# A change to a kernel

A Trainium2 kernel in raw Bass. Each change is traced through the code before it is run; then its result is given, and at the end why.

## The inputs

From the reference program:

~~~python
kernel_name = 'mk_early_fusion_d1_tok_img1024_r4_64d3b9'
~~~

The reference program's inputs, by name, type and shape:

~~~text
x: float32 [8, 512, 256, 4]
txt: float32 [8, 77, 256]
L0_tok_weight: float32 [256, 4]
L0_tok_weighted_sum: float32 [256, 256]
L0_attn_in_proj_weight: float32 [768, 256]
L0_attn_in_proj_bias: float32 [768]
L0_attn_logit_scale: float32 [16, 1, 1]
L0_attn_head_scale: float32 [16, 1, 1]
L0_attn_out_w: float32 [256, 256]
L0_attn_out_b: float32 [256]
L0_ffn_gamma1: float32 [256]
L0_ffn_Wq: float32 [256, 256]
L0_ffn_bq: float32 [256]
L0_ffn_Wdown: float32 [256, 64]
L0_ffn_bdown: float32 [64]
L0_ffn_Wup: float32 [64, 512]
L0_ffn_bup: float32 [512]
L0_ffn_Wo: float32 [256, 256]
L0_ffn_bo: float32 [256]
L0_ffn_gamma2: float32 [256]
L0_ffn_Wg: float32 [256, 8]
L0_ffn_bg: float32 [8]
L0_ffn_We: float32 [8, 256, 256]
~~~

## The kernel

This version passes the check below. Parts that the changes do not touch are left out, as marked.

~~~python
import concourse.bass as bass
from concourse import mybir
from contextlib import ExitStack
F32 = mybir.dt.float32
BF16 = mybir.dt.bfloat16
F16 = mybir.dt.float16
U32 = mybir.dt.uint32
I32 = mybir.dt.int32
ALU = mybir.AluOpType
ACT = mybir.ActivationFunctionType
AX = mybir.AxisListType
P = 128
B = 8
N_IMG, N_TXT = 512, 77
D = 256
KC = D // P
H, HD = 16, 16
FX = D * 4
XC = FX // P
IMG_TILES = N_IMG * B // P
TOKENS = (N_IMG + N_TXT) * B
TILES = -(-TOKENS // P)
TAIL = TOKENS - (TILES - 1) * P
LAT = 64
E = 8
BIG = float(2 ** 120)
RSQRT_MAGIC = 0x5F3759DF
LN_EPS, RMS_EPS = 1e-5, 1e-6
MEAN, RS, NM, RR = range(4)
XB = 6
XT = 3
MIX = 4
HEAD = range(TILES - 2, TILES + 1)
AHEAD = 4
WS = 256.0
NBIAS = 3 * D + D + D + D + E
BC = -(-NBIAS // P)
def wait(eng, sem, value):
    if not isinstance(value, int) or value > 0:
        eng.wait_ge(sem, value)
def settle(eng, sem):
    eng.wait_ge(sem, 1)
def tiles_in_order(eng, body, back, ahead, unroll=2, last_ahead=None, start=None, then=None):
    first = -(-(back + 1) // unroll) * unroll
    turns = (TILES - (last_ahead or ahead) - first) // unroll
    for i in range(-ahead if start is None else start, first):
        body(i, i % unroll)
    with eng.Fori(first // unroll, first // unroll + turns) as g:
        for p in range(unroll):
            body(g * unroll + p, p)
    for i in range(first + unroll * turns, TILES + back):
        body(i, i % unroll)
        if then:
            then(i)
def in_tail(head, i):
    if i in HEAD:
        turn = i - HEAD[-1] - 1
        head(turn, turn % 2)
def real(i, k):
    return not isinstance(i, int) or 0 <= i + k < TILES
def build(nc, x, txt, wst_in, w_rep, in_w, logit, head, out_w, g1, wq, wd, bd, wu, bu, bv, bo, bq,
          wo, g2, wg, we, biases, bscale_c, ident_c, amask_c, fmask_c, out):
    with ExitStack() as ctx, ExitStack() as phase1:
        def sb(name, shape, dt=F32, stack=ctx):
            return stack.enter_context(nc.sbuf_tensor(name, shape, dt))
        def halves(name, shape):
            return sb(name + "_h", shape, F16), sb(name + "_l", shape, F16)
        def sem(name):
            return ctx.enter_context(nc.semaphore(name))
# ... lines 70 to 72 left out
        inw_h, inw_l = halves("inw", [P, KC, 3 * D])
# ... lines 74 to 86 left out
        brow = sb("brow", [3, P * BC], BF16)
        ones3 = sb("ones3", [3, P], BF16)
        am = sb("am", [4, P + 512], BF16)
        fm = sb("fm", [2, P + 512], BF16)
# ... lines 91 to 97 left out
        vaug = [sb(f"vaug{p}", [P, H, HD + 1]) for p in range(3)]
        lat = sb("lat", [LAT + 1, P])
        lat_h, lat_l = halves("lat", [LAT + 1, P])
        qraw = sb("qraw", [P, D])
        qpad = sb("qpad", [P, H, 32])
        v48 = [sb(f"v48_{p}", [P, 16, 48]) for p in range(2)]
        def sb1(name, shape, dt=F32):
            return sb(name, shape, dt, phase1)
        def halves1(name, shape):
            return sb1(name + "_h", shape, F16), sb1(name + "_l", shape, F16)
        wst = sb1("wst", [P, 2, D])
        wrep = sb1("wrep", [P, 4, D])
        tokw = sb1("tokw", [P, XC, D])
# ... lines 111 to 129 left out
        xbuf = [sb1(f"xbuf{b}", [P, XC, P]) for b in range(XB)]
        x_t = [halves1(f"x_t{b}", [P, XC, P]) for b in range(XT)]
        st1 = sb1("st1", [P, TILES, 6])
        warm = sb1("warm", [P, 1])
        bv_s = sb1("bv_s", [P, KC])
        bank = [ctx.enter_context(nc.psum_tensor(f"bank{n}", [P, 512], F32)) for n in range(8)]
        def product(dst, a_h, a_l, b_h, b_l, chunks, start=True, stop=True):
            for c in range(chunks):
                nc.tensor.matmul(dst, a_h(c), b_h(c), start=start and c == 0, stop=False)
                nc.tensor.matmul(dst, a_h(c), b_l(c), start=False, stop=False)
                last = nc.tensor.matmul(dst, a_l(c), b_h(c), start=False, stop=stop and c == chunks - 1)
            return last
        def rows_times(dst, t_h, t_l, w_h, w_l, bias=None):
            last = product(dst, lambda c: t_h[:, c, :], lambda c: t_l[:, c, :], w_h, w_l, KC, stop=bias is None)
            if bias is not None:
                last = nc.tensor.matmul(dst, ones3[:, :], brow[:, bias], start=False, stop=True)
            return last
        wa_in, wf_in, we_in, b_in, tokw_in, c_in, txt_in, txt_zero = (
            sem(n) for n in ("wa_in", "wf_in", "we_in", "b_in", "tokw_in", "c_in", "txt_in", "txt_zero"))
        x_in = [sem(f"x_in{b}") for b in range(XB)]
# ... lines 150 to 159 left out
        def coefficients(pool, lo, hi):
# ... lines 161 to 167 left out
            nc.gpsimd.tensor_tensor(rs, rs, ln_eps[:, :].to_broadcast([P, hi - lo]), ALU.add)
            nc.gpsimd.tensor_scalar(nm, mean, -1.0, None, ALU.mult).then_inc(veps_ready, 1)
            pool.wait_ge(veps_ready, n)
            nc.gpsimd.tensor_tensor(rs, rs, neghalf[:, lo:hi], ALU.pow).then_inc(rs_ready, 1)
# ... lines 172 to 186 left out
        WU_AT, TXT_AT, BIAS_AT = 19, 5, 13
        with nc.Block() as block:
            @block.sync
            def _(sp):
                sp.dma_start(wst[:, :, :], wst_in).then_inc(tokw_in, 16)
                sp.dma_start(wrep[:, :, :], w_rep.unsqueeze(0).to_broadcast([P, 4 * D])).then_inc(tokw_in, 16)
                def tile(i):
                    if i >= XB:
                        sp.wait_ge(lo_ready, i - XB + 1)
                    sp.dma_start(xbuf[i % XB][:, :, :], x[i * P:(i + 1) * P, :]).then_inc(x_in[i % XB], 16)
                def load(sem_in, *items):
                    for dst, src in items:
                        sp.dma_start(dst, src).then_inc(sem_in, 16)
                for i in range(4):
                    tile(i)
                full = TILES - 1 - IMG_TILES
                sp.wait_ge(txt_zero, 1)
                load(txt_in, (h_all[:, IMG_TILES:TILES - 1, :], txt[0:full * P, :].rearrange("(n p) f -> p n f", p=P)),
                     (h_all[0:TAIL, TILES - 1, :], txt[full * P:full * P + TAIL, :]))
                for i in range(4, IMG_TILES):
                    tile(i)
                    if i == 5:
                        load(wa_in, (inw[:, :, :], in_w.rearrange("(c p) n -> p c n", p=P)),
                             (outw[:, :, :], out_w.rearrange("(c p) n -> p c n", p=P)), (headw[:, :], head))
                    if i == 7:
                        load(b_in, (bv_s[:, :], bv), (bo_s[:, :], bo.unsqueeze(0).to_broadcast([P, D])),
                             (bq_s[:, :], bq.unsqueeze(0).to_broadcast([P, D])), (bias_f[:, :], biases),
                             (bias_s[:, :], bscale_c), (ls[:, :], logit.unsqueeze(0).to_broadcast([P, H])))
                    if i == 9:
                        load(wf_in, (wq_s[:, :, :], wq.rearrange("(c p) n -> p c n", p=P)),
                             (wd_s[:, :, :], wd.rearrange("(c p) n -> p c n", p=P)), (wu_s[0:LAT, :], wu),
                             (wu_s[LAT:LAT + 1, :], bu.unsqueeze(0)), (g1_s[:, :], g1), (g2_s[:, :], g2))
                    if i == 10:
                        load(wf_in, (wo_s[:, :, :], wo.rearrange("(c p) n -> p c n", p=P)),
                             (wg_s[:, :, :], wg.rearrange("(c p) n -> p c n", p=P)), (bd_s[:, :], bd.unsqueeze(1)))
                    if i == 11:
                        load(c_in, (ident[:, :], ident_c), (am_f[:, :], amask_c), (fm_f[:, :], fmask_c))
                    if 12 <= i < 20 and i % 2 == 0:
                        c, k = (i - 12) // 4, (i - 12) // 2 % 2
                        load(we_in, (we_s[:, c, 4 * k:4 * k + 4, :],
                                     we[4 * k:4 * k + 4, c * P:(c + 1) * P, :].rearrange("e p f -> p e f")))
                sp.wait_ge(parts_ready, 3)
                for k in range(3):
                    sp.dma_start(brow[k:k + 1, :], bias_p[k][:, :]).then_inc(brow_in, 16)
                sp.wait_ge(brow_in, 16 * 3)
            @block.scalar
            def _(act):
                act.wait_ge(consts_ready, 1)
                nc.scalar.activation(warm[:, :], ln_eps[:, :], ACT.Copy)
                def high(i):
                    act.wait_ge(x_in[i % XB], 16 * (i // XB + 1))
                    if i >= XT:
                        act.wait_ge(mix_done, i - XT + 1)
                    nc.scalar.activation(x_t[i % XT][0][:, :, :], xbuf[i % XB][:, :, :], ACT.Copy).then_inc(hi_ready, 1)
                def keep(i):
                    act.wait_ge(mix_done, i + 1)
                    nc.scalar.activation(h_all[:, i, :], bank[i % MIX][:, 0:D], ACT.Copy, scale=1.0 / WS).then_inc(h_ready, 1)
                def piece(n):
                    w, w_h, _, of, c, part = pieces[n]
                    if n == 0:
                        act.wait_ge(wa_in, 16 * 3)
                        act.wait_ge(gains_ready, 1)
                    if n == attn_pieces:
                        act.wait_ge(wf_in, 16 * 9)
                        act.wait_ge(gains_ready, 2)
                    if n == ffn_pieces:
                        act.wait_ge(we_in, 16 * 4)
                    nc.scalar.activation(w_h[:, c, part], w[:, c, part], ACT.Identity,
                                         scale=gain[of][:, c:c + 1]).then_inc(w_hi, 1)
                high(0)
                for d in range(4):
                    act.wait_ge(tokw_f, d + 1)
                    nc.scalar.activation(tokw_h[:, 2 * d:2 * d + 2, :], tokw[:, 2 * d:2 * d + 2, :], ACT.Copy).then_inc(tokw_hi, 1)
                for i in range(1, IMG_TILES):
                    high(i)
                    if i >= XT:
                        keep(i - XT)
                    for n in due.get(i, ()):
                        piece(n)
                    if i == WU_AT:
                        nc.scalar.activation(wu_h[:, :], wu_s[:, :], ACT.Copy).then_inc(w_hi, 1)
                for i in range(IMG_TILES - XT, IMG_TILES):
                    keep(i)
            @block.gpsimd
            def _(pool):
                nc.gpsimd.memset(h_all[96:128, TILES - 1, :], 0.0).then_inc(txt_zero, 1)
                pool.wait_ge(txt_zero, 1)
                nc.gpsimd.memset(neghalf[:, :], -0.5)
                nc.gpsimd.memset(onehalf[:, :], 1.5)
                nc.gpsimd.memset(ln_eps[:, :], LN_EPS)
                nc.gpsimd.memset(rms_eps[:, :], RMS_EPS)
                nc.gpsimd.memset(gain["one"][:, :], WS)
                nc.gpsimd.memset(ones3[:, :], 1.0)
                nc.gpsimd.memset(kpad[:, :, :, :], 0.0)
                nc.gpsimd.memset(qpad[:, :, :], 0.0)
                for p in range(3):
                    nc.gpsimd.memset(vaug[p][:, :, HD:HD + 1], 1.0)
                for p in range(2):
                    nc.gpsimd.memset(v48[p][:, :, 33:48], 0.0)
                    last = nc.gpsimd.memset(v48[p][:, :, 32:33], 1.0)
                last.then_inc(consts_ready, 1)
                pool.wait_ge(consts_ready, 1)
                nc.gpsimd.memset(lat[LAT:LAT + 1, :], 1.0).then_inc(consts_ready, 1)
                pool.wait_ge(consts_ready, 2)
                coefficients(pool, IMG_TILES, TILES)
                pool.wait_ge(wa_in, 16 * 3)
                nc.gpsimd.tensor_scalar(gain["head"][:, :], headw[:, :], WS, None, ALU.mult).then_inc(gains_ready, 1)
                pool.wait_ge(b_in, 16 * 6)
                wide = bv_s[:, :].unsqueeze(2).to_broadcast([P, KC, P])
                nc.gpsimd.tensor_copy(bv_h[:, :, :], wide).then_inc(bv_ready, 1)
                pool.wait_ge(bv_ready, 1)
                nc.gpsimd.tensor_tensor(bv_l[:, :, :], wide, bv_h[:, :, :], ALU.subtract).then_inc(bv_ready, 1)
                pool.wait_ge(wf_in, 16 * 9)
                nc.gpsimd.tensor_scalar(gain["g1"][:, :], g1_s[:, :], WS, None, ALU.mult)
                nc.gpsimd.tensor_copy(gain["gate"][:, :], g2_s[:, :])
                nc.gpsimd.tensor_scalar(gain["g2"][:, :], g2_s[:, :], WS, None, ALU.mult).then_inc(gains_ready, 1)
                pool.wait_ge(c_in, 16 * 3)
                nc.gpsimd.tensor_copy(am[:, :], am_f[:, :])
                nc.gpsimd.tensor_copy(fm[:, :], fm_f[:, :]).then_inc(consts_ready, 1)
                for lo in range(0, early, 8):
                    coefficients(pool, lo, lo + 8)
            @block.vector
            def _(dve):
                def low(i):
                    dve.wait_ge(hi_ready, i + 1)
                    nc.vector.tensor_tensor(x_t[i % XT][1][:, :, :], xbuf[i % XB][:, :, :], x_t[i % XT][0][:, :, :],
                                            ALU.subtract).then_inc(lo_ready, 1)
                def weight(d):
                    if d == 0:
                        dve.wait_ge(tokw_in, 32)
                    nc.vector.scalar_tensor_tensor(out=tokw[:, 2 * d:2 * d + 2, :], in0=wst[:, :, :], scalar=WS,
                                                   in1=wrep[:, d, :].unsqueeze(1).to_broadcast([P, 2, D]),
                                                   op0=ALU.mult, op1=ALU.mult).then_inc(tokw_f, 1)
                def weight_low(d):
                    dve.wait_ge(tokw_hi, d + 1)
                    nc.vector.tensor_tensor(tokw_l[:, 2 * d:2 * d + 2, :], tokw[:, 2 * d:2 * d + 2, :],
                                            tokw_h[:, 2 * d:2 * d + 2, :], ALU.subtract).then_inc(tokw_ready, 1)
                def stats(i, n, taken, kept):
                    nc.vector.bn_stats(st1[:, i, :], h_all[:, i, :]).then_inc(taken, 1)
                    dve.wait_ge(taken, n)
                    nc.vector.bn_aggr(cf_all[:, i, 0:2], st1[:, i, :]).then_inc(kept, 1)
                def take(i):
                    dve.wait_ge(h_ready, i + 1)
                    stats(i, i + 1, st_ready, cf_ready)
                def text(n):
                    if n == 0:
                        dve.wait_ge(txt_in, 32)
                        dve.wait_ge(consts_ready, 2)
                    stats(IMG_TILES + n, n + 1, st_txt, cf_txt)
                def piece(n):
                    w, w_h, w_l, of, c, part = pieces[n]
                    dve.wait_ge(w_hi, n + 1 if n < 14 else n + 2)
                    nc.vector.scalar_tensor_tensor(out=w_l[:, c, part], in0=w[:, c, part], scalar=gain[of][:, c:c + 1],
                                                   in1=w_h[:, c, part], op0=ALU.mult, op1=ALU.subtract)
# ... lines 341 to 343 left out
                    def linked(op):
                        nonlocal n
                        n += 1
                        op.then_inc(link1, 1)
                        dve.wait_ge(link1, n)
# ... lines 349 to 380 left out
            def _(pe):
                def mix(i):
                    pe.wait_ge(lo_ready, i + 1)
                    if i >= MIX:
                        pe.wait_ge(h_ready, i - MIX + 1)
                    t_h, t_l = x_t[i % XT]
                    for c in range(XC):
                        if i == 0 and c % 2 == 0:
                            pe.wait_ge(tokw_ready, c // 2 + 1)
                        last = product(bank[i % MIX][:, 0:D], lambda _: t_h[:, c, :], lambda _: t_l[:, c, :],
                                       lambda _: tokw_h[:, c, :], lambda _: tokw_l[:, c, :], 1,
                                       start=c == 0, stop=c == XC - 1)
                    last.then_inc(mix_done, 1)
                for i in range(IMG_TILES):
                    mix(i)
                pe.wait_ge(c_in, 16 * 3)
        phase1.close()
        xn = sb("xn", [P, D])
        xt_h, xt_l = halves("xt", [P, KC, P])
# ... lines 400 to 441 left out
        gate = [sb(f"gate{p}", [P, E]) for p in range(2)]
        acc = sb("acc", [P, D])
        res = sb("res", [P, D])
        names = ("ls_ready", "a_xn", "a_xnps", "a_xth", "a_xtl", "a_qkm", "a_vm", "a_sq", "a_qkr", "a_v", "a_ss", "a_half",
                 "a_shift", "a_guess", "a_lsq", "a_qk", "a_qkt", "a_s", "a_max", "a_sub", "a_exp", "a_prt", "a_av", "a_rsum",
                 "a_on", "a_onps", "a_onh", "a_onl", "a_out", "a_h", "a_st", "a_mv", "a_keep", "p_newton", "p_rn", "p_kpad", "p_bias",
                 "bvec_ps", "bvec_ready")
        (ls_ready, a_xn, a_xnps, a_xth, a_xtl, a_qkm, a_vm, a_sq, a_qkr, a_v, a_ss, a_half,
         a_shift, a_guess, a_lsq, a_qk, a_qkt, a_s, a_max, a_sub, a_exp, a_prt, a_av, a_rsum,
         a_on, a_onps, a_onh, a_onl, a_out, a_h, a_st, a_mv, a_keep, p_newton, p_rn, p_kpad, p_bias,
         bvec_ps, bvec_ready) = map(sem, names)
        b_xt, b_qk, b_v, b_s, b_o, b_ot, b_out = bank[0:7]
        p_mv, p_var, p_rs, p_ms, p_mse, p_rms, p_rr, p_all = (
            sem(n) for n in ("p_mv", "p_var", "p_rs", "p_ms", "p_mse", "p_rms", "p_rr", "p_all"))
        def ffn_coefficients(pool, j):
            at = bass.ds(j, 1)
            nc.gpsimd.tensor_copy(mv3[:, :], cf_all[:, at, 0:2].squeeze(1)).then_inc(p_mv, 1)
# ... lines 459 to 475 left out
            settle(pool, consts_ready)
            pool.wait_ge(p_rr, j + 1)
            nc.gpsimd.tensor_copy(cf_all[:, at, :], cf[:, :].unsqueeze(1)).then_inc(p_all, 1)
        names = ("f_hn", "f_hnps", "f_hth", "f_htl", "f_q", "f_down", "f_lat", "f_lath", "f_latl", "f_qraw", "f_qpad", "f_kv", "f_kvt", "f_qt",
                 "f_s", "f_max", "f_sub", "f_exp", "f_prt", "f_av", "f_of", "f_rsum", "f_on", "f_onps", "f_onh", "f_onl",
                 "f_wo", "f_x2", "f_ss2", "f_h2", "f_h2ps", "f_h2h", "f_h2l", "f_gate", "f_gmax", "f_gexp", "f_grec",
                 "f_gmul", "f_we", "f_comb", "f_acc", "f_x1", "p_x1", "p_hx2", "p_t2", "p_r2", "out_done")
        (f_hn, f_hnps, f_hth, f_htl, f_q, f_down, f_lat, f_lath, f_latl, f_qraw, f_qpad, f_kv, f_kvt, f_qt,
         f_s, f_max, f_sub, f_exp, f_prt, f_av, f_of, f_rsum, f_on, f_onps, f_onh, f_onl,
         f_wo, f_x2, f_ss2, f_h2, f_h2ps, f_h2h, f_h2l, f_gate, f_gmax, f_gexp, f_grec,
         f_gmul, f_we, f_comb, f_acc, f_x1, p_x1, p_hx2, p_t2, p_r2, out_done) = map(sem, names)
        b_turn, b_q, b_kv, b_we, b_s3, b_o3, b_hn = bank[0], bank[1], bank[2], bank[3:5], bank[5], bank[6], bank[7]
        b_down, b_gate, b_wo = b_turn[0:LAT, D:D + P], b_q[:, D:D + E], b_hn[:, 0:D]
        EP = 2
        STEPS = E // EP
        def ffn_pe(pe):
            def experts(i, p, s):
                if real(i, -2):
                    wait(pe, f_comb, (i - 2) * STEPS + s - 1)
                    rows_times(b_we[s % 2][:, :], *h2_t[p], lambda c: we_h[:, c, s * EP:(s + 1) * EP, :],
                               lambda c: we_l[:, c, s * EP:(s + 1) * EP, :]).then_inc(f_we, 1)
            def scores(pairs):
                for pair in pairs:
                    for j in range(4):
                        q = slice(32 * j, 32 * j + 32)
                        last = nc.tensor.matmul(b_s3[q, pair * 32:pair * 32 + 32],
                                                fq_t[q, 2 * pair:2 * pair + 2, :].rearrange("r t h -> r (t h)"),
                                                kv_t[q, :, 2 * pair:2 * pair + 2],
                                                start=False, stop=True, skip_group_check=True)
                return last
            def sums(pairs, p):
                for pair in pairs:
                    for j in range(4):
                        q = slice(32 * j, 32 * j + 32)
                        last = nc.tensor.matmul(b_o3[q, pair * 32:pair * 32 + 32], v48[p][q, pair, 16:48],
                                                pr_t[0][q, pair, :], start=True, stop=True)
                return last
            def body(i, p):
                if real(i, 0):
                    pe.wait_ge(f_qt, i + 1)
                    nc.tensor.matmul(b_s3[:, :], fm[:, 0:P], fm[:, P:], start=True, stop=True,
                                     skip_group_check=True)
                    scores(range(0, 8))
                if real(i, -1):
                    pe.wait_ge(f_on, i)
                    wait(pe, f_h2l, i - 1)
                    if real(i, 0):
                        pe.wait_ge(f_lat, i + 1)
                    for c in range(KC):
                        last = nc.tensor.transpose(b_turn[:, c * P:(c + 1) * P],
                                                   on[:, :, :].rearrange("p h d -> p (h d)")[:, c * P:(c + 1) * P],
                                                   ident[:, :])
                    last.then_inc(f_onps, 1)
                if real(i, 1):
                    pe.wait_ge(f_htl, i + 2)
                    wait(pe, f_gexp, i - 1)
                    rows_times(b_q[:, 0:D], hn_h, hn_l, lambda c: wq_h[:, c, :],
                               lambda c: wq_l[:, c, :]).then_inc(f_q, 1)
                if real(i, 0):
                    scores(range(8, 16)).then_inc(f_s, 1)
                experts(i, p, 0)
                if real(i, 1):
                    wait(pe, f_onl, i)
                    product(b_down, lambda c: wd_h[:, c, :], lambda c: wd_l[:, c, :], lambda c: hn_h[:, c, :],
                            lambda c: hn_l[:, c, :], KC).then_inc(f_down, 1)
                experts(i, p, 1)
                if real(i, -1):
                    pe.wait_ge(f_onl, i)
                    rows_times(b_wo, on_h, on_l, lambda c: wo_h[:, c, :], lambda c: wo_l[:, c, :]).then_inc(f_wo, 1)
                if real(i, 1):
                    pe.wait_ge(f_latl, i + 2)
                    wait(pe, f_kvt, i + 1)
                    nc.tensor.matmul(b_kv[:, :], lat_h[:, :], wu_h[:, :], start=True, stop=False)
                    nc.tensor.matmul(b_kv[:, :], lat_h[:, :], wu_l[:, :], start=False, stop=False)
                    nc.tensor.matmul(b_kv[:, :], lat_l[:, :], wu_h[:, :], start=False, stop=True).then_inc(f_kv, 1)
                if real(i, 0):
                    settle(pe, c_in)
# ... lines 553 to 558 left out
                if real(i, -1):
                    pe.wait_ge(f_h2, i)
                    for c in range(KC):
                        last = nc.tensor.transpose(b_turn[:, c * P:(c + 1) * P], h2[:, c * P:(c + 1) * P], ident[:, :])
                    last.then_inc(f_h2ps, 1)
                if real(i, 2):
                    pe.wait_ge(f_hn, i + 3)
                    wait(pe, f_x2, i)
                    for c in range(KC):
                        last = nc.tensor.transpose(b_hn[:, c * P:(c + 1) * P], hn[:, c * P:(c + 1) * P], ident[:, :])
                    last.then_inc(f_hnps, 1)
                experts(i, p, 3)
                if real(i, -1):
# ... lines 572 to 574 left out
                    rows_times(b_gate, *h2_t[1 - p], lambda c: wg_h[:, c, :], lambda c: wg_l[:, c, :],
                               slice(6 * D, 6 * D + E)).then_inc(f_gate, 1)
            return body
        def ffn_act(act):
            def body(i, p):
                if real(i, -1):
                    act.wait_ge(f_onps, i)
                    wait(act, f_wo, i - 1)
                    nc.scalar.activation(on_h[:, :, :], b_turn[:, 0:D], ACT.Copy).then_inc(f_onh, 1)
                if real(i, 1):
                    act.wait_ge(f_q, i + 2)
                    wait(act, f_qpad, i + 1)
                    nc.scalar.activation(qraw[:, :], b_q[:, 0:D], ACT.Copy, scale=1.0 / WS).then_inc(f_qraw, 1)
                if real(i, 0):
                    act.wait_ge(f_sub, i + 1)
                    wait(act, f_prt, i)
                    nc.scalar.activation(pr[:, :, :], sc[:, :, :], ACT.Exp, scale=HD ** -0.5).then_inc(f_exp, 1)
                if real(i, 1):
                    act.wait_ge(f_down, i + 2)
                    wait(act, f_latl, i + 1)
                    nc.scalar.activation(lat[0:LAT, :], b_down, ACT.Identity, bias=bd_s[:, :],
                                         scale=1.0 / WS).then_inc(f_lat, 1)
                    act.wait_ge(f_lat, i + 2)
                    wait(act, f_kv, i + 1)
                    nc.scalar.activation(lat_h[:, :], lat[:, :], ACT.Copy).then_inc(f_lath, 1)
                if real(i, -1):
                    act.wait_ge(f_x2, i)
                    wait(act, p_t2, i - 1)
                    nc.scalar.activation(junk[:, :], x2[:, :], ACT.Square, scale=D ** -0.5,
                                         accum_out=ss2[:, :]).then_inc(f_ss2, 1)
                if real(i, 0):
                    settle(act, ls_ready)
                    wait(act, p_x1, i)
                    act.wait_ge(p_all, i + 1)
                    at = bass.ds(i, 1)
                    nc.scalar.activation(x1[:, :], h_all[:, at, :].squeeze(1), ACT.Identity,
                                         bias=cf_all[:, at, NM:NM + 1].squeeze(1),
                                         scale=cf_all[:, at, RS:RS + 1].squeeze(1)).then_inc(f_x1, 1)
                if real(i, -1):
                    act.wait_ge(f_h2ps, i)
                    wait(act, f_gate, i - 2)
                    wait(act, f_we, (i - 2) * STEPS)
                    nc.scalar.activation(h2_t[1 - p][0][:, :, :], b_turn[:, 0:D], ACT.Copy).then_inc(f_h2h, 1)
                if real(i, 2):
                    act.wait_ge(f_hnps, i + 3)
                    wait(act, f_down, i + 2)
                    nc.scalar.activation(hn_h[:, :, :], b_hn[:, 0:D], ACT.Copy).then_inc(f_hth, 1)
                if real(i, -1):
                    act.wait_ge(f_gmax, i)
                    wait(act, f_gmul, i - 1)
                    nc.scalar.activation(gexp[:, :], b_gate, ACT.Exp, bias=gmax[:, :],
                                         accum_out=gsum[:, :]).then_inc(f_gexp, 1)
            return body
        def ffn_dve(dve):
            def combine(i, p, s):
                if not real(i, -2):
                    return
                dve.wait_ge(f_we, (i - 2) * STEPS + s + 1)
                if s == 0:
                    dve.wait_ge(f_gmul, i - 1)
                    dve.wait_ge(p_hx2, i - 1)
                else:
                    dve.wait_ge(f_comb, (i - 2) * STEPS + s)
                for k in range(EP):
                    e = s * EP + k
                    if k:
                        dve.wait_ge(f_acc, (i - 2) * STEPS + s + 1)
                    if e == E - 1:
                        wait(dve, out_done, (i - 2) * 16)
# ... lines 644 to 725 left out
        def ffn_pool(pool):
            def body(i, p):
                if real(i, 1):
                    pool.wait_ge(f_qraw, i + 2)
                    wait(pool, f_qt, i + 1)
                    nc.gpsimd.tensor_tensor(qpad[:, :, 0:HD], qraw[:, :].rearrange("p (h d) -> p h d", d=HD),
                                            bq_s[:, :].rearrange("p (h d) -> p h d", d=HD), ALU.add).then_inc(f_qpad, 1)
                if real(i, AHEAD) and real(i, 0):
                    ffn_coefficients(pool, i + AHEAD)
                if real(i, -1):
                    pool.wait_ge(f_ss2, i)
                    nc.gpsimd.tensor_tensor(t2[:, :], ss2[:, :], rms_eps[:, :], ALU.add).then_inc(p_t2, 1)
                    pool.wait_ge(p_t2, i)
                    wait(pool, f_h2, i - 1)
                    nc.gpsimd.tensor_tensor(r2[:, :], t2[:, :], neghalf[:, 0:1], ALU.pow).then_inc(p_r2, 1)
                    settle(pool, consts_ready)
                    wait(pool, f_acc, (i - 3) * STEPS + 1)
                    nc.gpsimd.tensor_tensor(hx2[1 - p][:, :], h_all[:, bass.ds(i - 1, 1), :].squeeze(1), x2[:, :],
                                            ALU.add).then_inc(p_hx2, 1)
                if real(i, 0):
                    pool.wait_ge(f_x1, i + 1)
                    wait(pool, f_x2, i)
                    nc.gpsimd.tensor_tensor(x1b[:, :], x1[:, :], bo_s[:, :], ALU.add).then_inc(p_x1, 1)
            return body
        with nc.Block() as block:
            @block.tensor
            def _(pe):
                def sums(i, p, half):
                    if not real(i, -1):
                        return
                    if half == 0:
                        settle(pe, c_in)
                        pe.wait_ge(a_prt, i)
                        pe.wait_ge(a_v, i)
                    for h in range(half * 8, half * 8 + 8):
                        for j in range(4):
                            q = slice(32 * j, 32 * j + 32)
                            last = nc.tensor.matmul(b_o[q, h * 17:h * 17 + 17], pr_t[(p + 2) % 3][q, h, :],
                                                    vaug[(p + 2) % 3][q, h, :], start=True, stop=True)
                    if half == 1:
                        last.then_inc(a_av, 1)
                def scores(pairs):
                    for pair in pairs:
                        for j in range(4):
                            q = slice(32 * j, 32 * j + 32)
                            last = nc.tensor.matmul(b_s[q, pair * 64:pair * 64 + 64], q_t[q, pair, :], k_t[q, pair, :],
                                                    start=False, stop=True, skip_group_check=True)
                    return last
                def body(i, p):
                    if real(i, 0):
                        pe.wait_ge(a_qkt, i + 1)
                        wait(pe, a_sub, i)
                        nc.tensor.matmul(b_s[:, :], am[:, 0:P], am[:, P:], start=True, stop=True,
                                         skip_group_check=True)
                        scores(range(0, 4))
                    if real(i, 0):
                        scores(range(4, 8)).then_inc(a_s, 1)
                    if real(i, -2):
                        pe.wait_ge(a_onl, i - 1)
                        wait(pe, a_h, i - 2)
                        if isinstance(i, int) and i == 2:
                            pe.wait_ge(bvec_ready, 1)
                        rows_times(b_out[:, 0:D], on_h, on_l, lambda c: outw_h[:, c, :], lambda c: outw_l[:, c, :]).then_inc(a_out, 1)
                    if real(i, 3):
                        pe.wait_ge(a_xn, i + 4)
                        wait(pe, a_xtl, i + 3)
                        for c in range(KC):
                            last = nc.tensor.transpose(b_xt[:, c * P:(c + 1) * P], xn[:, c * P:(c + 1) * P], ident[:, :])
                        last.then_inc(a_xnps, 1)
                    sums(i, p, 0)
                    sums(i, p, 1)
                    if real(i, 2):
                        pe.wait_ge(a_xtl, i + 3)
                        wait(pe, a_qkr, i + 2)
                        rows_times(b_qk[:, :], xt_h, xt_l, lambda c: inw_h[:, c, 0:2 * D],
                                   lambda c: inw_l[:, c, 0:2 * D], slice(0, 2 * D)).then_inc(a_qkm, 1)
                    if real(i, 2):
                        wait(pe, a_v, i + 2)
                        rows_times(b_v[:, 0:D], xt_h, xt_l, lambda c: inw_h[:, c, 2 * D:3 * D],
                                   lambda c: inw_l[:, c, 2 * D:3 * D]).then_inc(a_vm, 1)
                    if real(i, -1):
                        pe.wait_ge(a_on, i)
                        for c in range(KC):
                            last = nc.tensor.transpose(b_ot[:, c * P:(c + 1) * P],
                                                       on[:, :, :].rearrange("p h d -> p (h d)")[:, c * P:(c + 1) * P],
                                                       ident[:, :])
                        last.then_inc(a_onps, 1)
                rows_times(b_out[:, 0:D], bv_h, bv_l, lambda c: outw_h[:, c, :], lambda c: outw_l[:, c, :],
                           slice(3 * D, 4 * D)).then_inc(bvec_ps, 1)
                head = ffn_pe(pe)
                tiles_in_order(pe, body, 2, 3, 3, then=lambda i: in_tail(head, i))
            @block.scalar
            def _(act):
                nc.scalar.activation(ls[:, :], ls[:, :], ACT.Exp).then_inc(ls_ready, 1)
                def body(i, p):
                    if real(i, 3):
                        settle(act, tokw_ready)
                        wait(act, a_xnps, i + 3)
                        at = bass.ds(i + 3, 1)
                        nc.scalar.activation(xn[:, :], h_all[:, at, :].squeeze(1), ACT.Identity,
                                             bias=cf_all[:, at, NM:NM + 1].squeeze(1),
                                             scale=cf_all[:, at, RS:RS + 1].squeeze(1)).then_inc(a_xn, 1)
                    if real(i, 0):
                        act.wait_ge(a_sub, i + 1)
                        wait(act, a_prt, i)
                        nc.scalar.activation(pr[:, :, :], sc[:, :, :], ACT.Exp).then_inc(a_exp, 1)
                    if real(i, 2):
                        act.wait_ge(a_qkm, i + 3)
                        wait(act, a_ss, i + 2)
                        nc.scalar.activation(sq[:, :, :], b_qk[:, :], ACT.Square, scale=1.0 / WS).then_inc(a_sq, 1)
                        wait(act, a_qk, i)
                        nc.scalar.activation(qkr[(p + 2) % 3][:, :], b_qk[:, :], ACT.Copy, scale=1.0 / WS).then_inc(a_qkr, 1)
                    if real(i, 3):
                        act.wait_ge(a_xnps, i + 4)
                        wait(act, a_vm, i + 3)
                        nc.scalar.activation(xt_h[:, :, :], b_xt[:, 0:D], ACT.Copy).then_inc(a_xth, 1)
                    if real(i, -1):
                        act.wait_ge(a_onps, i)
                        wait(act, a_out, i - 1)
                        nc.scalar.activation(on_h[:, :, :], b_ot[:, 0:D], ACT.Copy).then_inc(a_onh, 1)
                    if real(i, 2):
                        act.wait_ge(a_vm, i + 3)
                        wait(act, a_av, i)
                        nc.scalar.activation(vaug[(p + 2) % 3][:, :, 0:HD], b_v[:, 0:D], ACT.Copy, scale=1.0 / WS).then_inc(a_v, 1)
                head = ffn_act(act)
                tiles_in_order(act, body, 2, 3, 3, then=lambda i: in_tail(head, i))
            @block.vector
            def _(dve):
                s3 = b_s[:, :].rearrange("p (h m) -> p h m", h=H)
                o3 = b_o[:, 0:H * 17].rearrange("p (h d) -> p h d", d=17)
                dve.wait_ge(bvec_ps, 1)
                nc.vector.tensor_scalar(bvec[:, :], b_out[:, 0:D], 1.0 / WS, None, ALU.mult).then_inc(bvec_ready, 1)
                def body(i, p):
                    if real(i, 0):
                        dve.wait_ge(a_s, i + 1)
                        nc.vector.tensor_reduce(smax[:, :], s3, AX.X, ALU.max).then_inc(a_max, 1)
                    if real(i, -2):
# ... lines 863 to 866 left out
                        nc.vector.scalar_tensor_tensor(out=hi, in0=b_out[:, 0:D], scalar=1.0 / WS, in1=hi,
                                                       op0=ALU.mult, op1=ALU.add).then_inc(a_h, 1)
                    if real(i, 0):
                        dve.wait_ge(a_max, i + 1)
                        wait(dve, a_exp, i)
                        nc.vector.tensor_tensor(sc[:, :, :], s3, smax[:, :].unsqueeze(2).to_broadcast([P, H, 32]),
                                                ALU.subtract).then_inc(a_sub, 1)
                    if real(i, -2):
                        settle(dve, tokw_ready)
                        dve.wait_ge(a_h, i - 1)
                        nc.vector.bn_stats(st[:, :], hi).then_inc(a_st, 1)
                        settle(dve, tokw_ready)
# ... lines 879 to 892 left out
                    if real(i, -1):
                        dve.wait_ge(a_av, i)
                        nc.vector.reciprocal(rsum[:, :], o3[:, :, HD:HD + 1]).then_inc(a_rsum, 1)
                    if real(i, 1):
                        dve.wait_ge(a_qkr, i + 2)
                        dve.wait_ge(a_lsq, i + 2)
                        nc.vector.tensor_tensor(qn[:, :, :], qkr[(p + 1) % 3][:, 0:D].rearrange("p (h d) -> p h d", d=HD),
# ... lines 900 to 932 left out
            def _(pool):
                coefficients(pool, early, IMG_TILES)
                def body(i, p):
                    if real(i, 2):
                        n = 11 * (i + 2)
                        for k in range(3):
                            for m, (o, a, b, op) in enumerate(((rt, rn, rn, ALU.mult), (rt, rt, half_ss, ALU.mult),
                                                               (rt, onehalf, rt, ALU.subtract), (rn, rn, rt, ALU.mult))):
                                if k == 0 and m == 0:
                                    pool.wait_ge(a_guess, i + 3)
                                else:
                                    pool.wait_ge(p_newton, n + 4 * k + m)
                                step = nc.gpsimd.tensor_tensor(o[:, :], a[:, :], b[:, :], op)
                                step.then_inc(p_newton if (k, m) != (2, 3) else p_rn, 1)
                        raw = qkr[(p + 2) % 3]
                        settle(pool, consts_ready)
                        pool.wait_ge(a_qkr, i + 3)
                        pool.wait_ge(p_rn, i + 3)
                        wait(pool, a_qkt, i + 2)
                        nc.gpsimd.tensor_tensor(kpad[:, :, 0:4:3, :], raw[:, D:2 * D].rearrange("p (a s d) -> p a s d", s=2, d=HD),
                                                rn[:, H:].rearrange("p (a s) -> p a s", s=2).unsqueeze(3).to_broadcast([P, 8, 2, HD]),
                                                ALU.mult).then_inc(p_kpad, 1)
                    if real(i, 1):
                        if isinstance(i, int) and i == -1:
                            pool.wait_ge(bvec_ready, 1)
                        settle(pool, consts_ready)
                        pool.wait_ge(a_xn, i + 2)
                        hi = h_all[:, bass.ds(i + 1, 1), :].squeeze(1)
                        nc.gpsimd.tensor_tensor(hi, hi, bvec[:, :], ALU.add).then_inc(p_bias, 1)
                head = ffn_pool(pool)
                def then(i):
                    k = i + 1 - HEAD[0]
                    for j in range(2 * k, 2 * k + 2):
                        if 0 <= j < AHEAD:
                            pool.wait_ge(a_keep, j + 1)
                            ffn_coefficients(pool, j)
                    in_tail(head, i)
                tiles_in_order(pool, body, 2, 3, 3, then=then)
        with nc.Block() as block:
            @block.tensor
            def _(pe):
                tiles_in_order(pe, ffn_pe(pe), 2, 3, start=0)
            @block.scalar
            def _(act):
                tiles_in_order(act, ffn_act(act), 2, 3, start=0)
            @block.vector
            def _(dve):
                tiles_in_order(dve, ffn_dve(dve), 2, 3, start=0)
            @block.gpsimd
            def _(pool):
                tiles_in_order(pool, ffn_pool(pool), 2, 3, last_ahead=AHEAD, start=0)
            @block.sync
            def _(sp):
                with sp.Fori(0, TILES - 1) as i:
                    sp.wait_ge(f_comb, (i + 1) * STEPS)
                    sp.dma_start(out[bass.ds(i * P, P), :], res[:, :]).then_inc(out_done, 16)
                sp.wait_ge(f_comb, TILES * STEPS)
                sp.dma_start(out[(TILES - 1) * P:TOKENS, :], res[0:TAIL, :]).then_inc(out_done, 16)
                sp.wait_ge(out_done, TILES * 16)
def kernel(**inputs):
# ... lines 993 to 996 left out
    def rows(t):
        return np.ascontiguousarray(np.swapaxes(t, 0, 1)).reshape(t.shape[0] * t.shape[1], -1)
    def columns(v):
        return v.reshape(KC, P).T
    p, c = np.arange(P), np.arange(512)
    def mask(group, of_row, of_column):
        k = np.arange(group)[:, None]
        return np.concatenate([(of_row(p) == k), (of_column(c) != k) * -BIG], axis=1).astype(np.float32)
# ... lines 1005 to 1026 left out
    for name, v in arrays.items():
        put[f"in_{name}"] = np.ascontiguousarray(v)
        args[name] = nc.dram_tensor(f"in_{name}", v.shape, mybir.dt.from_np(v.dtype), kind="ExternalInput").ap()
    out = nc.dram_tensor("out", (TOKENS, D), F32, kind="ExternalOutput").ap()
# ... lines 1031 to 1035 left out
~~~

## The check

Each version is built for the chip and then run in the instruction-level simulator with its race detector on. The run must end, and the outputs must be finite and agree with the reference within bounds. A version can fail by a data race, a semaphore race, a deadlock, NaN or inf, wrong values, a read of memory that it has not written, or a refusal by the build. The simulator fills memory that was never written with NaN and refuses most reads of bytes that still belong to an earlier tile. The race detector takes semaphore waits and drains, with what follows from them, as order. Queue order serves between TensorE's matmuls and transposes, except in the row-tile case below; on another engine it does not order a compute instruction's write after an earlier compute instruction's read, whatever the distance. It also counts as data races, when nothing orders them, two engines on one PSUM bank and 32-partition quadrant, reads included; two matmuls from different row tiles of one tiling mode into one bank and quadrant; and two Pool instructions in which different Q7 cores both read or both write the same 16 partitions, the cores being counted from each operand's start partition. A wait on an engine's compute instruction covers its earlier compute instructions. Most reads of SBUF or PSUM bytes last written under another tensor's name are refused, padding included.

## Change 1, to the kernel above

~~~diff
--- before.py
+++ after.py
@@ -101,6 +101,9 @@
         qraw = sb("qraw", [P, D])
         qpad = sb("qpad", [P, H, 32])
         v48 = [sb(f"v48_{p}", [P, 16, 48]) for p in range(2)]
+        amask = sb("amask", [P, 512])
+        fmask = sb("fmask", [P, 512])
+        qkbias = sb("qkbias", [P, 512])
         def sb1(name, shape, dt=F32):
             return sb(name, shape, dt, phase1)
         def halves1(name, shape):
@@ -133,14 +136,16 @@
         warm = sb1("warm", [P, 1])
         bv_s = sb1("bv_s", [P, KC])
         bank = [ctx.enter_context(nc.psum_tensor(f"bank{n}", [P, 512], F32)) for n in range(8)]
-        def product(dst, a_h, a_l, b_h, b_l, chunks, start=True, stop=True):
+        def product(dst, a_h, a_l, b_h, b_l, chunks, start=True, stop=True, onto=False):
             for c in range(chunks):
-                nc.tensor.matmul(dst, a_h(c), b_h(c), start=start and c == 0, stop=False)
-                nc.tensor.matmul(dst, a_h(c), b_l(c), start=False, stop=False)
-                last = nc.tensor.matmul(dst, a_l(c), b_h(c), start=False, stop=stop and c == chunks - 1)
+                nc.tensor.matmul(dst, a_h(c), b_h(c), start=start and c == 0, stop=False, skip_group_check=onto)
+                nc.tensor.matmul(dst, a_h(c), b_l(c), start=False, stop=False, skip_group_check=onto)
+                last = nc.tensor.matmul(dst, a_l(c), b_h(c), start=False, stop=stop and c == chunks - 1,
+                                        skip_group_check=onto)
             return last
-        def rows_times(dst, t_h, t_l, w_h, w_l, bias=None):
-            last = product(dst, lambda c: t_h[:, c, :], lambda c: t_l[:, c, :], w_h, w_l, KC, stop=bias is None)
+        def rows_times(dst, t_h, t_l, w_h, w_l, bias=None, onto=False):
+            last = product(dst, lambda c: t_h[:, c, :], lambda c: t_l[:, c, :], w_h, w_l, KC, start=not onto,
+                           stop=bias is None, onto=onto)
             if bias is not None:
                 last = nc.tensor.matmul(dst, ones3[:, :], brow[:, bias], start=False, stop=True)
             return last
@@ -445,11 +450,11 @@
         names = ("ls_ready", "a_xn", "a_xnps", "a_xth", "a_xtl", "a_qkm", "a_vm", "a_sq", "a_qkr", "a_v", "a_ss", "a_half",
                  "a_shift", "a_guess", "a_lsq", "a_qk", "a_qkt", "a_s", "a_max", "a_sub", "a_exp", "a_prt", "a_av", "a_rsum",
                  "a_on", "a_onps", "a_onh", "a_onl", "a_out", "a_h", "a_st", "a_mv", "a_keep", "p_newton", "p_rn", "p_kpad", "p_bias",
-                 "bvec_ps", "bvec_ready")
+                 "bvec_ps", "bvec_ready", "mask_ps", "mask_ready", "a_mask", "a_bias")
         (ls_ready, a_xn, a_xnps, a_xth, a_xtl, a_qkm, a_vm, a_sq, a_qkr, a_v, a_ss, a_half,
          a_shift, a_guess, a_lsq, a_qk, a_qkt, a_s, a_max, a_sub, a_exp, a_prt, a_av, a_rsum,
          a_on, a_onps, a_onh, a_onl, a_out, a_h, a_st, a_mv, a_keep, p_newton, p_rn, p_kpad, p_bias,
-         bvec_ps, bvec_ready) = map(sem, names)
+         bvec_ps, bvec_ready, mask_ps, mask_ready, a_mask, a_bias) = map(sem, names)
         b_xt, b_qk, b_v, b_s, b_o, b_ot, b_out = bank[0:7]
         p_mv, p_var, p_rs, p_ms, p_mse, p_rms, p_rr, p_all = (
             sem(n) for n in ("p_mv", "p_var", "p_rs", "p_ms", "p_mse", "p_rms", "p_rr", "p_all"))
@@ -479,11 +484,11 @@
         names = ("f_hn", "f_hnps", "f_hth", "f_htl", "f_q", "f_down", "f_lat", "f_lath", "f_latl", "f_qraw", "f_qpad", "f_kv", "f_kvt", "f_qt",
                  "f_s", "f_max", "f_sub", "f_exp", "f_prt", "f_av", "f_of", "f_rsum", "f_on", "f_onps", "f_onh", "f_onl",
                  "f_wo", "f_x2", "f_ss2", "f_h2", "f_h2ps", "f_h2h", "f_h2l", "f_gate", "f_gmax", "f_gexp", "f_grec",
-                 "f_gmul", "f_we", "f_comb", "f_acc", "f_x1", "p_x1", "p_hx2", "p_t2", "p_r2", "out_done")
+                 "f_gmul", "f_we", "f_comb", "f_acc", "f_x1", "p_x1", "p_hx2", "p_t2", "p_r2", "f_mask", "out_done")
         (f_hn, f_hnps, f_hth, f_htl, f_q, f_down, f_lat, f_lath, f_latl, f_qraw, f_qpad, f_kv, f_kvt, f_qt,
          f_s, f_max, f_sub, f_exp, f_prt, f_av, f_of, f_rsum, f_on, f_onps, f_onh, f_onl,
          f_wo, f_x2, f_ss2, f_h2, f_h2ps, f_h2h, f_h2l, f_gate, f_gmax, f_gexp, f_grec,
-         f_gmul, f_we, f_comb, f_acc, f_x1, p_x1, p_hx2, p_t2, p_r2, out_done) = map(sem, names)
+         f_gmul, f_we, f_comb, f_acc, f_x1, p_x1, p_hx2, p_t2, p_r2, f_mask, out_done) = map(sem, names)
         b_turn, b_q, b_kv, b_we, b_s3, b_o3, b_hn = bank[0], bank[1], bank[2], bank[3:5], bank[5], bank[6], bank[7]
         b_down, b_gate, b_wo = b_turn[0:LAT, D:D + P], b_q[:, D:D + E], b_hn[:, 0:D]
         EP = 2
@@ -512,9 +517,9 @@
                 return last
             def body(i, p):
                 if real(i, 0):
+                    settle(pe, c_in)
                     pe.wait_ge(f_qt, i + 1)
-                    nc.tensor.matmul(b_s3[:, :], fm[:, 0:P], fm[:, P:], start=True, stop=True,
-                                     skip_group_check=True)
+                    pe.wait_ge(f_mask, i + 1)
                     scores(range(0, 8))
                 if real(i, -1):
                     pe.wait_ge(f_on, i)
@@ -589,6 +594,9 @@
                     act.wait_ge(f_sub, i + 1)
                     wait(act, f_prt, i)
                     nc.scalar.activation(pr[:, :, :], sc[:, :, :], ACT.Exp, scale=HD ** -0.5).then_inc(f_exp, 1)
+                if real(i, 1):
+                    wait(act, f_sub, i + 1)
+                    nc.scalar.activation(b_s3[:, :], fmask[:, :], ACT.Copy).then_inc(f_mask, 1)
                 if real(i, 1):
                     act.wait_ge(f_down, i + 2)
                     wait(act, f_latl, i + 1)
@@ -773,10 +781,9 @@
                     return last
                 def body(i, p):
                     if real(i, 0):
+                        settle(pe, c_in)
                         pe.wait_ge(a_qkt, i + 1)
-                        wait(pe, a_sub, i)
-                        nc.tensor.matmul(b_s[:, :], am[:, 0:P], am[:, P:], start=True, stop=True,
-                                         skip_group_check=True)
+                        pe.wait_ge(a_mask, i + 1)
                         scores(range(0, 4))
                     if real(i, 0):
                         scores(range(4, 8)).then_inc(a_s, 1)
@@ -796,9 +803,9 @@
                     sums(i, p, 1)
                     if real(i, 2):
                         pe.wait_ge(a_xtl, i + 3)
-                        wait(pe, a_qkr, i + 2)
+                        pe.wait_ge(a_bias, i + 3)
                         rows_times(b_qk[:, :], xt_h, xt_l, lambda c: inw_h[:, c, 0:2 * D],
-                                   lambda c: inw_l[:, c, 0:2 * D], slice(0, 2 * D)).then_inc(a_qkm, 1)
+                                   lambda c: inw_l[:, c, 0:2 * D], onto=True).then_inc(a_qkm, 1)
                     if real(i, 2):
                         wait(pe, a_v, i + 2)
                         rows_times(b_v[:, 0:D], xt_h, xt_l, lambda c: inw_h[:, c, 2 * D:3 * D],
@@ -812,11 +819,19 @@
                         last.then_inc(a_onps, 1)
                 rows_times(b_out[:, 0:D], bv_h, bv_l, lambda c: outw_h[:, c, :], lambda c: outw_l[:, c, :],
                            slice(3 * D, 4 * D)).then_inc(bvec_ps, 1)
+                nc.tensor.matmul(b_s[:, :], am[:, 0:P], am[:, P:], start=True, stop=True)
+                nc.tensor.matmul(b_ot[:, :], fm[:, 0:P], fm[:, P:], start=True, stop=True)
+                nc.tensor.matmul(b_qk[:, :], ones3[:, :], brow[:, 0:2 * D], start=True, stop=True).then_inc(mask_ps, 1)
                 head = ffn_pe(pe)
                 tiles_in_order(pe, body, 2, 3, 3, then=lambda i: in_tail(head, i))
             @block.scalar
             def _(act):
                 nc.scalar.activation(ls[:, :], ls[:, :], ACT.Exp).then_inc(ls_ready, 1)
+                act.wait_ge(mask_ps, 1)
+                nc.scalar.activation(qkbias[:, :], b_qk[:, :], ACT.Copy)
+                nc.scalar.activation(amask[:, :], b_s[:, :], ACT.Copy)
+                nc.scalar.activation(fmask[:, :], b_ot[:, :], ACT.Copy).then_inc(mask_ready, 1)
+                act.wait_ge(mask_ready, 1)
                 def body(i, p):
                     if real(i, 3):
                         settle(act, tokw_ready)
@@ -829,12 +844,18 @@
                         act.wait_ge(a_sub, i + 1)
                         wait(act, a_prt, i)
                         nc.scalar.activation(pr[:, :, :], sc[:, :, :], ACT.Exp).then_inc(a_exp, 1)
+                    if real(i, 1):
+                        wait(act, a_sub, i + 1)
+                        nc.scalar.activation(b_s[:, :], amask[:, :], ACT.Copy).then_inc(a_mask, 1)
                     if real(i, 2):
                         act.wait_ge(a_qkm, i + 3)
                         wait(act, a_ss, i + 2)
                         nc.scalar.activation(sq[:, :, :], b_qk[:, :], ACT.Square, scale=1.0 / WS).then_inc(a_sq, 1)
                         wait(act, a_qk, i)
                         nc.scalar.activation(qkr[(p + 2) % 3][:, :], b_qk[:, :], ACT.Copy, scale=1.0 / WS).then_inc(a_qkr, 1)
+                    if real(i, 3):
+                        wait(act, a_qkr, i + 3)
+                        nc.scalar.activation(b_qk[:, :], qkbias[:, :], ACT.Copy).then_inc(a_bias, 1)
                     if real(i, 3):
                         act.wait_ge(a_xnps, i + 4)
                         wait(act, a_vm, i + 3)
~~~

### Trace

1. The diff in order.
 - SBUF tensors `amask`, `fmask`, `qkbias`, each [128, 512] fp32, 2 KiB per partition.
 - `product` and `rows_times` gain `onto`, which drops the first `start=True` and skips the group check.
 - New semaphores: `mask_ps`, `mask_ready`, `a_mask`, `a_bias`, `f_mask`.
 - ffn PE: the `fm` matmul into `b_s3` (bank 5) is removed; waits on `c_in` and `f_mask` are added.
 - ffn ACT: `fmask` is copied into `b_s3` under `real(i, 1)`.
 - Attention PE: the `am` matmul into `b_s` (bank 3) and its `a_sub` wait are removed; `a_mask` is waited on instead. The qk product goes onto bank 1 after `a_bias`, without the brow matmul.
 - Prologue: PE builds three patterns in banks 3, 5 and 1, and ACT copies them to SBUF.
 - Attention ACT: copies `amask` into `b_s` and `qkbias` into `b_qk`.

2. New SBUF names. Who writes them? ACT writes all three after `act.wait_ge(mask_ps, 1)`. `mask_ready` is incremented on the last copy and awaited, which covers the earlier two copies and their PSUM reads. The first loop writes into banks 1 and 3 therefore follow ACT's own reads. `am`, `fm` and `brow` were filled in the previous block, and `ones3` too. The growth is 6 KiB; the total cannot be formed. ACT may write fp32 to PSUM, so the operands are legal.

3. Bank 1, first trips. ACT at i=-3 writes bias (`a_bias`=1) with no `a_qkr` wait, after `mask_ready`. ACT at i=-2 waits `a_qkr` 1, which is produced only under `real(i, 2)`, at i=-2, earlier in the same body. PE at i=-2 waits `a_bias` 1, already reached at i=-3. No cycle. At i=10 PE waits 13, incremented by ACT at i=9. The last bias is written at i=TILES-4 and used at TILES-3. The previous readers of `b_qk` are the Square and the Copy on ACT, both covered by `a_qkr`.

4. Bank 1, written bits. Does `start=False` accumulate onto ACT's data? The Trainium skill's PSUM page says ScalarE writes leave the bits alone and a matmul without `first_mm` adds where the bit is set. The prologue matmul over all 512 columns and 128 partitions sets every bit. No other `start=True` hits bank 1 until the head's `b_q` at i=TILES, after the last qk product. Closed: the bias is added.

5. Bank 3. ACT at i=-1 writes the mask, `a_mask`=1; PE at i=0 waits 1. At i=0 ACT waits `a_sub` 1, after which DVE's max and subtract reads of tile 0 are done (`a_max` precedes `a_sub`), then writes the mask for tile 1. PE at i=1 waits 2. The last write is at i=TILES-2. The removed `wait(pe, a_sub, i)` is implied through `a_mask`. Bits are set by the prologue, and nothing clears them: `b_we[0]` first appears at ffn i=2. Closed.

6. Bank 5 written bits. `b_ot` and `b_s3` are both bank 5. The prologue matmul sets all its bits, but each attention turn from i=1 transposes into `b_ot[:, c * P:(c + 1) * P]` for c=0, 1. If a transpose starts its own group, it clears the whole bank's bits; after c=1 only columns 128 to 255 stay set. Then ffn tile 0 runs `scores` with `start=False` over columns 0 to 511. Where the bit is clear the score overwrites the -2^120 mask. Formerly the `fm` matmul with `start=True` set the bits each tile. So tile 0 loses its mask on columns 0 to 127 and 256 to 511, giving finite wrong softmax weights; from tile 1 on the bits are set by tile 0's own scores. This is a wrong-value fault.

7. Bank 5 ordering at the handover. When is the first `fmask` write? `in_tail` calls `head(turn)` for i in `HEAD`: i=TILES-2, TILES-1, TILES give turns -3, -2, -1. At turn -1 `real(-1, 1)` holds, so ACT writes `b_s3` while the attention block still runs, and `wait(act, f_sub, 0)` emits nothing.
 At i=TILES, attention PE (`real(i, -1)`) transposes tile TILES-1 into `b_ot`. ACT waits `a_onps` TILES and reads it into `on_h`. The low half `a_onl` is produced by neither ACT, PE nor Pool in the printed code, so it belongs to DVE's left-out part; a low half of `b_ot` minus `on_h` has to read bank 5.

8. Does anything order that DVE read before ACT's write? ACT's waits between its `on_h` copy and the mask write: `f_q` 1 only, since `f_qpad` 0 is dropped and the `f_sub` exp branch is not real. `f_q` 1 comes from PE at turn -1, which waits `f_htl` 1. By its index pattern that is made by DVE at turn -2, after attention i=TILES-1, before the DVE work of i=TILES. PE's own waits at i=TILES are `a_onl` TILES-1 (tile TILES-2) and `a_on` TILES, which precedes `a_onl` TILES. PE awaits `a_onl` TILES only at i=TILES+1. So ACT's full-bank write and DVE's read of the last tile's `b_ot` have no order: same bank, all four quadrants, overlapping bytes.

9. Also ACT's own write follows its `on_h` read of `b_ot` in the same bank. Its increment `a_onh` is not awaited by ACT before the mask write, and queue order does not order a write after an earlier read there. `f_q` cannot imply it: PE issues `f_q` without waiting on `a_onh` TILES. This second unordered pair lies wholly in printed lines: `on_h` read of `b_ot[:, 0:D]`, then the write of `b_s3[:, :]`.

10. Steady state of ffn. ACT at i=0 waits `f_sub` 1, then writes for tile 1 (`f_mask`=2); PE at i=1 waits 2. `f_sub` is already awaited for the exp. No deadlock. The last write is at TILES-2. Closed.

11. Weighing. Banks 1 and 3 hold up. Bank 5 carries two faults: the early `fmask` write in the head turn, unordered with the reads of `b_ot` by ACT (printed) and DVE (inferred), and the cleared bits that lose tile 0's mask. The race lies at i=TILES of the attention block, before ffn tile 0 computes, and the detector judges order rather than timing. A data race is forecast first, with wrong values behind it.

Verdict before the run: it fails with a data race (chance of passing: 4 in 100).

### Result

The version failed with a data race.

~~~text
PsumBankConflict: PSUM bank conflict (core 0): Activation WRITE(bank5) and the earlier DVE READ(bank5) both use PSUM bank 5, partitions 0-31, and nothing orders them: the earlier instruction is DVE instruction #847 and engine Activation is only synchronized with DVE instructions through #846.
Prior Instruction I-3781 : DVE TensorTensor wait:S[a_out]>=36 out=[dt.float16@on_t_l_set:[[256, 128], [1, 256]]] in=[dt.float32@bank5_set:[[512, 128], [1, 256]], dt.float16@on_t_h_set:[[256, 128], [1, 256]]] op=AluOpType.subtract  update:S[a_onl]++1
Current Instruction I-3245 : ACT Activation out=[dt.float32@bank5_set:[[512, 128], [1, 512]]] in=[dt.float32@fmask_set:[[512, 128], [1, 512]], 0, 1, 0] func=ActivationFunctionType.Copy  update:S[f_mask]++1
~~~

## Trying a fix

Steps 7 and 8 found this race: ACT's `f_mask` copy I-3245 against DVE #847, the low-half subtract I-3781 that raises `a_onl`, with ACT synchronized only through #846. Step 6's cleared bits have the same root, bank 5 being readied before attention releases it, so both are mended.

~~~diff
--- before.py
+++ after.py
@@ -520,5 +520,8 @@
                     settle(pe, c_in)
                     pe.wait_ge(f_qt, i + 1)
-                    pe.wait_ge(f_mask, i + 1)
+                    if isinstance(i, int) and i == 0:
+                        nc.tensor.matmul(b_s3[:, :], fm[:, 0:P], fm[:, P:], start=True, stop=True,
+                                         skip_group_check=True)
+                    wait(pe, f_mask, i)
                     scores(range(0, 8))
                 if real(i, -1):
@@ -595,5 +598,5 @@
                     wait(act, f_prt, i)
                     nc.scalar.activation(pr[:, :, :], sc[:, :, :], ACT.Exp, scale=HD ** -0.5).then_inc(f_exp, 1)
-                if real(i, 1):
+                if real(i, 0) and real(i, 1):
                     wait(act, f_sub, i + 1)
                     nc.scalar.activation(b_s3[:, :], fmask[:, :], ACT.Copy).then_inc(f_mask, 1)
~~~

ACT no longer touches bank 5 at head turn -1. Tile 0's mask comes from one `fm` matmul in the last block, where the passing kernel had it; it also sets every written bit. ACT's copy at i=0 then raises `f_mask` to 1, which PE awaits at i=1, and so on up to tile TILES-1, so the counts meet without a cycle. The remaining risk is a hidden fault in banks 1 or 3 or in left-out lines. Chance of passing: 87 in 100.

The patched version passed the check.

The run confirms the repair as a whole, though the patched version was not run on a chip. The patch cures the race: ACT does not write bank 5 until ffn turn 0. Tile 0 gives up its early ACT fill, and with it that overlap with attention, for one PE `fm` matmul; later tiles keep the change. That this matmul was needed for the written bits is not proven, since no run tested it alone. The two faults do not share one root, as the try says. Cleared bits would come from dropping the `start=True` fill after attention's transposes, and moving ACT's copy later would leave them clear.

## Why change 1 failed

The rule that decides the case stands in the check's text: two engines on one PSUM bank and quadrant need an order. Before the change, PE filled the bank-5 mask under `real(i, 0)`, which is never true in the head turns, so the end of the attention block kept the fill behind the last use of `b_ot`.

A chip could be harmed if the two accesses overlap or the write comes first. The Trainium skill's PSUM page gives `PSUM_COLLISION` and wrong reads for overlap, and an earlier mask write destroys the data DVE needs.

The trace in hindsight. The forecast named the reported pair, and steps 7 and 8 decided it. One statement is incomplete: step 8 lists PE's waits at i=TILES as `a_onl` and `a_on`, but the printed body also waits there for `c_in`, `a_h` 35, `a_prt` 37 and `a_v` 37; none of them asks for `a_onl` 37. Step 7 inferred DVE's read of bank 5 from left-out lines, and step 8 placed `f_htl` by index pattern; the message confirms the read and the missing order. Step 9's pair of ACT's `on_h` read and its own write was not reported, so the result leaves it open; the patched version has no head write. Step 6's cleared bits were never run as a fault and rest on an "If" about the transpose's start flag. The patched version avoids them either way, since the `fm` matmul with `start=True` sets all bits for tile 0.

To carry over. When a PSUM fill is moved one turn ahead of its use, run the first turns, including those overlapped with an earlier phase. Check which other name holds that bank, and whether any wait that remains, once those for 0 drop out, covers the last reads and writes under that name.
